# A change to a kernel

A Trainium2 kernel in Tile. Each change is traced through the code before it is run; then its result is given, and at the end why.

## The inputs

From the reference program:

~~~python
kernel_name = 'mk_gnn_resnorm_d2_gnn_r8_7fda78'
def setup_inputs(seed: int=0):
    np.random.seed(seed)
    _w = jnp.asarray
    def _rec_inputs():
        import jax
        import jax.numpy as jnp
        _gk = jax.random.key(seed)
        x = -0.0002117 + 1 * jax.random.normal(jax.random.fold_in(_gk, 1), (12500, 256), jnp.float32)
        src = jax.random.randint(jax.random.fold_in(_gk, 2), (200000,), 0, 12500, jnp.int32)
        dst = jax.random.randint(jax.random.fold_in(_gk, 3), (200000,), 0, 12500, jnp.int32)
        _o = jnp.argsort(dst, stable=True)
        src = src[_o]
        dst = dst[_o]
        return (x, src, dst)
    x, src, dst = _rec_inputs()
    def _L0_gnn_setup():
        import jax, jax.numpy as jnp
        import numpy as np
        N_NODES = 12500
        N_EDGES = 200000
        D = 256
        def _sage_layer(x, src, dst, inv_deg, W_self, W_neigh, b):
            agg = jax.ops.segment_sum(x[src], dst, num_segments=N_NODES)
            mean = agg * inv_deg[:, None]
            return x @ W_self + mean @ W_neigh + b
        key = jax.random.key(seed)
        ks = jax.random.split(key, 16)
        inp = {'features': jax.random.normal(ks[0], (N_NODES, D), dtype=jnp.float32), 'src': jax.random.randint(ks[1], (N_EDGES,), 0, N_NODES, dtype=jnp.int32), 'dst': jax.random.randint(ks[2], (N_EDGES,), 0, N_NODES, dtype=jnp.int32)}
        scale = 1.0 / np.sqrt(D)
        for i in range(3):
            inp[f'W{i}_self'] = jax.random.normal(ks[3 + 4 * i], (D, D), dtype=jnp.float32) * scale
            inp[f'W{i}_neigh'] = jax.random.normal(ks[4 + 4 * i], (D, D), dtype=jnp.float32) * scale
            inp[f'b{i}'] = jnp.zeros((D,), dtype=jnp.float32)
        return inp
    _L0_gnn_all = _L0_gnn_setup()
    _L0_gnn_in = {k: v for k, v in _L0_gnn_all.items() if k in ('W0_self', 'W0_neigh', 'b0', 'W1_self', 'W1_neigh', 'b1', 'W2_self', 'W2_neigh', 'b2')}
    del _L0_gnn_all
    def _L1_gnn_setup():
        import jax, jax.numpy as jnp
        import numpy as np
        N, D_DIM, K, R = (12500, 256, 4, 16)
        E_RAND = 200000
        ETA, LAM, C = (0.5, 0.1, 0.5)
        key = jax.random.key(seed)
        k1, k2, k3, k4 = jax.random.split(key, 4)
        Z = jax.random.normal(k1, (N, D_DIM), jnp.float32)
        U = jax.random.normal(k2, (K, D_DIM, R), jnp.float32) / np.float32(np.sqrt(D_DIM))
        Dmat = jax.random.normal(k3, (D_DIM, D_DIM), jnp.float32) / np.float32(np.sqrt(D_DIM))
        head_w = jnp.ones((K,), jnp.float32) / K
        rnd = jax.random.randint(k4, (2, E_RAND), 0, N)
        loops = jnp.stack([jnp.arange(N), jnp.arange(N)])
        edge_index = jnp.concatenate([rnd, loops], axis=1)
        return {'Z': Z, 'U': U, 'Dmat': Dmat, 'head_w': head_w, 'edge_index': edge_index}
    _L1_gnn_all = _L1_gnn_setup()
    _L1_gnn_in = {k: v for k, v in _L1_gnn_all.items() if k in ('U', 'Dmat', 'head_w')}
    del _L1_gnn_all
    return {'x': x, 'src': src, 'dst': dst, 'L0_gnn_W0_self': _L0_gnn_in['W0_self'], 'L0_gnn_W0_neigh': _L0_gnn_in['W0_neigh'], 'L0_gnn_b0': _L0_gnn_in['b0'], 'L0_gnn_W1_self': _L0_gnn_in['W1_self'], 'L0_gnn_W1_neigh': _L0_gnn_in['W1_neigh'], 'L0_gnn_b1': _L0_gnn_in['b1'], 'L0_gnn_W2_self': _L0_gnn_in['W2_self'], 'L0_gnn_W2_neigh': _L0_gnn_in['W2_neigh'], 'L0_gnn_b2': _L0_gnn_in['b2'], 'L1_gnn_U': _L1_gnn_in['U'], 'L1_gnn_Dmat': _L1_gnn_in['Dmat'], 'L1_gnn_head_w': _L1_gnn_in['head_w']}
~~~

## The kernel

This version passes the check below. Parts that the changes do not touch are left out, as marked.

~~~python
from contextlib import ExitStack
import concourse.bass as bass
import concourse.tile as tile
from concourse import mybir
from concourse.bass import ds
from concourse.masks import make_identity
from concourse._compat import with_exitstack
F32 = mybir.dt.float32
F32R = mybir.dt.float32r
BF16 = mybir.dt.bfloat16
I32 = mybir.dt.int32
U8 = mybir.dt.uint8
AF = mybir.ActivationFunctionType
OP = mybir.AluOpType
AX = mybir.AxisListType
PSUM = bass.MemoryType.PSUM
DRAM = bass.MemoryType.DRAM
SP = mybir.EngineType.SP
P = 128
NB = 125
TE = 125
GT = 14
GE = P * GT
XW = 264
PAD = 20000
# ... lines 26 to 37 stand in the diff
def tile_gnn_resnorm(
    ctx: ExitStack,
    tc: tile.TileContext,
    x: bass.AP,
    src: bass.AP,
    dst: bass.AP,
    w_self,
# ... lines 45 to 50 left out
):
    nc = tc.nc
    N, D = x.shape
    E = src.shape[0]
    K, _, R = u.shape
    KR = K * R
    DC = D // P
    NBLK = N // NB
    NG = -(-E // GE)
    L = len(w_self)
    AW = KR + K
    N0 = N - ND * P
    NQ = -(-N // P)
    NP = NQ * P
# ... lines 65 to 71 stand in the diff
    hs_d = [dram.tile([NP, 2 * D], F32, name=f"hs{l}_d") for l in range(L)]
    cnt_d = dram.tile([P, ND, NQ * P], U8, name="cnt_d")
    ends_d = dram.tile([N + P, 1], F32, name="ends_d")
    z_d = dram.tile([N, 2 * D], F32, name="z_d")
    zu_d = dram.tile([N, KR], F32, name="zu_d")
    rel_d = dram.tile([NG * GT, P], F32, name="rel_d")
# ... lines 78 to 86 stand in the diff
                   allow_small_or_imprecise_dtypes=True)
    npidx = const.tile([P, 1], F32, name="npidx")
    nc.vector.tensor_scalar_mul(npidx, pidx, -1.0)
    ones = const.tile([P, P], F32, name="ones")
    nc.vector.memset(ones, 1.0)
    eps_t = const.tile([P, 1], F32, name="eps_t")
    nc.vector.memset(eps_t, EPS)
    shrink = const.tile([P, 1], F32, name="shrink")
    nc.vector.memset(shrink, -0.05)
    def load_w(pool, ap, name, bufs=1):
# ... lines 97 to 99 left out
    def load_sage(pool, l):
        b = pool.tile([P, D], F32, name="b", bufs=2)
        nc.scalar.dma_start(b, bias[l][None, :].to_broadcast([P, D]))
        return load_w(pool, w_self[l], "ws", 2), load_w(pool, w_neigh[l], "wn", 2), b
    srcI = const.tile([P, NG, GT], I32, name="srcI")
    rel = const.tile([P, NG, GT], F32, name="rel")
    delta = const.tile([P, NG], F32, name="delta")
    starts = const.tile([1, NG], I32, name="starts")
    srel = const.tile([P, NGS, GT], F32, name="srel")
    sdelta = const.tile([P, NGS], F32, name="sdelta")
    sstarts = const.tile([1, NGS], I32, name="sstarts")
    mrel = const.tile([P, NM, GT], F32, name="mrel")
    mstarts = const.tile([1, NM], I32, name="mstarts")
    flag = const.tile([1, 1], I32, name="flag")
    calm = const.tile([1, 1], I32, name="calm")
    gz = const.tile([P, DC, D], F32, name="gz")
    gu = const.tile([KR, D], F32, name="gu")
    hmask = const.tile([KR, K], F32, name="hmask")
    with tc.tile_pool(name="prep", bufs=1) as prep, \
            tc.tile_pool(name="prep_ps", bufs=2, space=PSUM) as pps:
        dstI = prep.tile([P, NG, GT], I32, name="dstI")
        nc.vector.memset(dstI[:, NG - 1], PAD)
        nc.vector.memset(srcI[:, NG - 1], 0)
        last = (NG - 1) * GE
        full, rest = divmod(E - last, GT)
        EC = E // TE
        dall = prep.tile([TE, EC + SL], I32, name="dall")
        nc.vector.memset(dall[:, EC:], PAD)
        for t, ap, q in ((dstI, dst, nc.sync), (srcI, src, nc.scalar)):
            q.dma_start(t[:, :NG - 1], ap[:last].rearrange("(g p j) -> p g j", p=P, j=GT))
            q.dma_start(t[:full, NG - 1], ap[last:last + full * GT].rearrange("(p j) -> p j", j=GT))
            if rest:
                q.dma_start(t[full:full + 1, NG - 1, :rest], ap[E - rest:][None, :])
        nc.sync.dma_start(dall[:, :EC], dst.rearrange("(p j) -> p j", p=TE))
# ... lines 134 to 141 stand in the diff
        nc.vector.reduce_sum(vsum, viol, axis=AX.X)
        brow = prep.tile([1, NG], F32, name="brow")
        nc.vector.tensor_scalar(brow, dstI[0:1, :, 0], float(N - P), 0.0, op0=OP.min, op1=OP.max)
        nc.vector.memset(brow[:, 0:1], 0.0)
        nc.vector.tensor_copy(starts, brow)
        pb = pps.tile([P, NG], F32, name="pb", bufs=1)
        nc.tensor.matmul(pb, ones[0:1, :], brow, start=True, stop=True)
        base = prep.tile([P, NG], F32, name="base")
        nc.vector.tensor_copy(base, pb)
        nc.vector.memset(delta[:, 0:1], 0.0)
        nc.vector.tensor_sub(delta[:, 1:], base[:, 1:], base[:, :NG - 1])
        nc.vector.tensor_tensor(rel, dstI, base.unsqueeze(2).to_broadcast([P, NG, GT]), op=OP.subtract)
        srow = prep.tile([1, NGS], F32, name="srow")
        nc.vector.tensor_scalar_min(srow, brow[:, :NGS], float(N0 - P))
        nc.vector.tensor_copy(sstarts, srow)
        pb2 = pps.tile([P, NGS], F32, name="pb", bufs=1)
        nc.tensor.matmul(pb2, ones[0:1, :], srow, start=True, stop=True)
        sbase = prep.tile([P, NGS], F32, name="sbase")
        nc.vector.tensor_copy(sbase, pb2)
        nc.vector.memset(sdelta[:, 0:1], 0.0)
        nc.vector.tensor_sub(sdelta[:, 1:], sbase[:, 1:], sbase[:, :NGS - 1])
        nc.vector.tensor_tensor(srel, dstI[:, :NGS], sbase.unsqueeze(2).to_broadcast([P, NGS, GT]), op=OP.subtract)
        nc.vector.tensor_copy(mstarts, dstI[0:1, GD:, 0])
        mrow = prep.tile([1, NM], F32, name="mrow")
        nc.vector.tensor_copy(mrow, mstarts)
        pb3 = pps.tile([P, NM], F32, name="pb", bufs=1)
        nc.tensor.matmul(pb3, ones[0:1, :], mrow, start=True, stop=True)
        mbase = prep.tile([P, NM], F32, name="mbase")
# ... lines 170 to 179 stand in the diff
        gap = prep.tile([P, NG], F32, name="gap")
        nc.vector.tensor_scalar(gap, delta, float(P), None, op0=OP.is_gt)
        nc.vector.reduce_sum(bad[:, 1:2], gap, axis=AX.X)
        nc.vector.tensor_scalar(bad[:, 2:3], base[:, NG - 1:], float(N - P), None, op0=OP.is_lt)
        bads = prep.tile([P, 1], F32, name="bads")
# ... lines 185 to 191 stand in the diff
        uall = const.tile([P, DC, K, R], F32, name="uall")
        for c in range(DC):
            nc.scalar.dma_start(uall[:, c], u[:, c * P:(c + 1) * P, :].rearrange("k p r -> p k r"))
        hw = prep.tile([KR, K], F32, name="hw")
        nc.scalar.dma_start(hw, head_w[None, :].to_broadcast([KR, K]))
        gram = prep.tile([P, DC, D], F32, name="gram")
        for c in range(DC):
            pt = pps.tile([P, D], F32, name="pt")
            for j in range(DC):
                nc.tensor.matmul(pt, dm[:, j, c * P:(c + 1) * P], dm[:, j], start=j == 0, stop=j == DC - 1)
            nc.vector.tensor_copy(gram[:, c], pt)
        g1 = prep.tile([P, DC, D], F32, name="g1")
        for c in range(DC):
            pt = pps.tile([P, D], F32, name="pt")
            for k in range(DC):
                nc.tensor.matmul(pt, gram[:, k, c * P:(c + 1) * P], dm[:, k], start=k == 0, stop=k == DC - 1)
            nc.vector.tensor_sub(g1[:, c], dm[:, c], pt)
            nc.vector.tensor_scalar_mul(g1[:, c], g1[:, c], 0.5)
            nc.vector.tensor_add(g1[:, c, c * P:(c + 1) * P], g1[:, c, c * P:(c + 1) * P], ident)
        nc.vector.tensor_scalar_mul(gz, g1, 0.5)
        ptu = pps.tile([P, D], F32, name="pt")
# ... lines 213 to 215 left out
        hv = prep.tile([KR, K], F32, name="hv")
        nc.gpsimd.iota(hv, pattern=[[-R, K]], base=0, channel_multiplier=1,
                       allow_small_or_imprecise_dtypes=True)
        hge = prep.tile([KR, K], F32, name="hge")
        nc.vector.tensor_scalar(hge, hv, 0.0, None, op0=OP.is_ge)
        nc.vector.scalar_tensor_tensor(hmask, hv, float(R), hge, op0=OP.is_lt, op1=OP.mult)
        hmx = prep.tile([KR, 1], F32, name="hmx")
        nc.vector.tensor_reduce(hmx, hw, axis=AX.X, op=OP.max, negate=True)
        hex_ = prep.tile([KR, K], F32, name="hex_")
        nc.scalar.activation(hex_, hw, AF.Exp, bias=hmx)
        hsum = prep.tile([KR, 1], F32, name="hsum")
        nc.vector.reduce_sum(hsum, hex_, axis=AX.X)
        hrec = prep.tile([KR, 1], F32, name="hrec")
        nc.vector.reciprocal(hrec, hsum)
        hsel = prep.tile([KR, K], F32, name="hsel")
        hrow = prep.tile([KR, 1], F32, name="hrow")
        nc.vector.tensor_mul(hsel, hex_, hmask)
        nc.vector.reduce_sum(hrow, hsel, axis=AX.X)
        nc.vector.tensor_mul(hrow, hrow, hrec)
        nc.vector.tensor_scalar(gu, ptu[:KR, :], hrow, 0.5, op0=OP.mult, op1=OP.mult)
    def layernorm(wk, y, o):
        n = y.shape[0]
# ... lines 238 to 243 left out
        nc.vector.reciprocal(rs, rs)
        return nc.vector.tensor_scalar(o, y, mv[:, 0:1], rs, op0=OP.subtract, op1=OP.mult)
    def sage_own(wk, ps, wts, h, alone):
        n = h.shape[0]
        pt = ps.tile([P, 2, DC, n], F32, name="pT")
# ... lines 249 to 252 left out
        po = ps.tile([n, D], F32, name="pO")
# ... lines 254 to 264 left out
    def sage_post(wk, ps, l, wts, h, agg, inv, hn, xb):
        n = h.shape[0]
        pt, hT, po = sage_own(wk, ps, wts, h, False)
        mean = wk.tile([n, D], F32, name="mean")
        nc.scalar.activation(mean, agg, AF.Copy, scale=inv)
# ... lines 270 to 275 left out
    def project(wk, ps, zz, zu):
        n = zz.shape[0]
        pt = ps.tile([P, DC, n], F32, name="pT")
        for c in range(DC):
            nc.tensor.transpose(pt[:, c], zz[:, c * P:(c + 1) * P], ident[:n, :n])
        zT = wk.tile([P, DC, n], F32, name="zT")
        nc.vector.tensor_copy(zT, pt)
        pz = ps.tile([n, KR + D], F32, name="pT")
# ... lines 284 to 288 left out
        nc.scalar.activation(zz[:, D:], pz[:, KR:], AF.Copy)
        return nc.vector.tensor_copy(zu, pz[:, :KR])
    def attention_post(wk, ps, zz, acc, eps=1e-16, op=OP.add):
        n = zz.shape[0]
        den = wk.tile([n, K], F32, name="den")
        nc.vector.tensor_scalar(den, acc[:, KR:AW], eps, None, op0=op)
        nc.vector.reciprocal(den, den)
        ag = wk.tile([n, KR], F32, name="ag")
        nc.vector.tensor_mul(ag.rearrange("p (k r) -> p k r", r=R),
                             acc[:, :KR].rearrange("p (k r) -> p k r", r=R),
                             den.unsqueeze(2).to_broadcast([n, K, R]))
        pa = ps.tile([P, n], F32, name="pT")
        nc.tensor.transpose(pa[:KR], ag, ident[:n, :n])
        agT = wk.tile([KR, n], F32, name="agT")
        nc.scalar.activation(agT, pa[:KR], AF.Copy)
        pg = ps.tile([n, D], F32, name="pO")
# ... lines 305 to 310 left out
    def gather(dst_ap, table, idx):
        return nc.gpsimd.indirect_dma_start(
            out=dst_ap, out_offset=None, in_=table,
            in_offset=bass.IndirectOffsetOnAxis(ap=idx, axis=0))
    DATA = mybir.DependencyReason.DATA
    AFTER = mybir.DependencyInfo(mybir.DependencyClass.NoSync, DATA)
    DONE = mybir.DependencyInfo(mybir.DependencyClass.Sync, DATA)
    loads = [None]
    def group_rows(g, prior, how, first_of=starts):
        ins, (first,) = nc.values_load_multi_w_load_instructions(
            first_of[0:1, g:g + 1], engines=[SP], min_val=0, max_val=N - 1 if first_of is mstarts else N - P,
            skip_runtime_bounds_check_because="starts is held within 0 and N - P where it is made, mstarts has nodes")
        if prior is not None:
            for i in ins:
                tc.add_manual_dep(i.ins, prior.ins.name, how, reason="short-lived registers")
        return ds(first, P)
    def load_rows(t, table, g, first_of=starts):
        loads[0] = nc.sync.dma_start(t, table[group_rows(g, loads[0], AFTER, first_of), :])
    def store_rows(table, t, g, made, first_of=starts):
        nc.sync.dma_start(table[group_rows(g, made, DONE, first_of), :], t)
    def after(first, then):
        tc.add_manual_dep(then.ins, first.ins.name, AFTER, reason="the order of the work")
    steps = const.tile([P, P], F32, name="steps")
    nc.vector.tensor_scalar(steps, iota, -1.0, pidx, op0=OP.mult, op1=OP.add)
    def group_consts(cps, n=P):
        c = cps.tile([P, n], F32, name="gconst")
# ... lines 337 to 343 stand in the diff
    def carry(wk, pa, d, before):
        sh = wk.tile([P, P], F32, name="sh")
        nc.vector.tensor_scalar(sh, steps, d, None, op0=OP.is_equal)
        return nc.tensor.matmul(pa, sh, before, start=False, stop=True)
    def fast_sage():
        with ExitStack() as fx:
            wp = fx.enter_context(tc.tile_pool(name="sage_w", bufs=1))
            wk = fx.enter_context(tc.tile_pool(name="sage", bufs=2))
            cps = fx.enter_context(tc.tile_pool(name="sage_c", bufs=1, space=PSUM))
            ps = fx.enter_context(tc.tile_pool(name="sage_ps", bufs=1, space=PSUM))
            wts = [load_sage(wp, l) for l in range(2)]
            inv = wp.tile([P, NGS], F32, name="inv")
            invd = wp.tile([P, ND], F32, name="invd")
            top = wp.tile([P, K], F32, name="top")
# ... lines 358 to 364 stand in the diff
                m = min(P, NG * GT - a)
                pr = ps.tile([P, P], F32, name="pT")
                nc.tensor.transpose(pr[:m], rows2[:, a:a + m], ident)
                rt = wk.tile([P, P], F32, name="rt")
                nc.scalar.activation(rt[:m], pr[:m], AF.Copy)
                nc.sync.dma_start(rel_d[a:a + m, :], rt[:m])
            hq = [t.rearrange("(b p) c -> p b c", p=P) for t in hs_d]
            def clear(pool):
                zf = pool.tile([NP - N, 2 * D], F32, name="keys")
                nc.vector.memset(zf, 0.0)
                for t in hs_d:
                    nc.scalar.dma_start(t[N:, :], zf)
            def split(pool, psum, xt, hs):
                n, w = xt.shape[0], xt.shape[1]
                nc.scalar.activation(hs[:, 0], xt, AF.Copy)
                ph = psum.tile([n, w], F32, name="pc", bufs=2)
                nc.scalar.activation(ph, hs[:, 0].bitcast(F32), AF.Copy)
                return nc.vector.tensor_tensor(hs[:, 1], xt, ph, op=OP.subtract)
            def split_x(pool, psum, a, m):
                xt = wk.tile([P, D], F32, name="xb")
                nc.sync.dma_start(xt[:m], x[a:a + m, :])
                hs = pool.tile([P, 2, D], F32R, name="hs")
                split(pool, psum, xt[:m], hs[:m])
# ... lines 388 to 481 stand in the diff
                    nc.scalar.activation(hs[:, :D], po, AF.Relu)
                    hf = hs.bitcast(F32)
                    made = nc.vector.scalar_tensor_tensor(hs[:, D:], po, 0.0, hf[:, :D],
                                                          op0=OP.max, op1=OP.subtract)
                    put(hs_d[l + 1], hf, made)
                    return
                zu = wk.tile([P, KR], F32, name="zu")
                made = project(wk, ps, hn, zu)
                put(zu_d, zu, made)
                put(z_d, hn, made)
# ... lines 492 to 494 left out
                nc.vector.reduce_sum(nrm, sq.rearrange("p (k r) -> p k r", r=R), axis=AX.X)
                nc.vector.tensor_max(top, top, nrm)
            def sweeps(l, dk, dps):
                table = x if l == 0 else hd[l - 1]
                sg = SG if l else SG0
                sc = sg * P
                cq = cnt_d.rearrange("p k (b d) -> p k b d", d=P)
                for k0 in range(0, ND, sg):
                    assert len(whole) >= k0 + sg
                    px = [[dps.tile([P, 512], F32, name=f"px{f}{i}") for i in range(sc // 512)] for f in range(DC)]
                    for b in range(NQ):
                        if b % CB == 0:
                            c8 = dk.tile([P, sg, CB, P], U8, name="c8", bufs=3)
                            nc.sync.dma_start(c8, cq[:, k0:k0 + sg, b:b + CB])
                        if b % ZB == 0:
                            hz = dk.tile([P, ZB, 2 * D], F32, name="hz", bufs=3)
                            nc.sync.dma_start(hz, hq[l][:, b:b + ZB])
                        c32 = dk.tile([P, sc], F32R, name="c32", bufs=3)
                        nc.scalar.activation(c32.rearrange("p (k d) -> p k d", d=P), c8[:, :, b % CB], AF.Copy)
                        made = []
                        for f in range(DC):
                            for part in range(2):
                                a = part * D + f * P
                                for i in range(sc // 512):
                                    made.append(nc.tensor.matmul(
# ... lines 520 to 525 stand in the diff
                        for i in range(sc // 512):
                            nc.scalar.activation(aggT[:, f, i * 512:(i + 1) * 512], px[f][i], AF.Copy)
                    for d in range(sg):
                        at = N0 + (k0 + d) * P
                        rows = slice(at, at + P)
                        hb = wk.tile([P, D], F32, name="hb", bufs=3)
                        nc.sync.dma_start(hb, table[rows, :])
                        xb = None
                        if l == L - 1:
                            xb = wk.tile([P, D], F32, name="xb")
                            nc.sync.dma_start(xb, x[rows, :])
                        _, _, po = sage_own(wk, ps, wts[l], hb, True)
                        pn = ps.tile([P, D], F32, name="pO")
                        for c in range(DC):
                            nc.tensor.matmul(pn, aggT[:, c, d * P:(d + 1) * P], wts[l][1][:, c],
                                             start=c == 0, stop=c == DC - 1)
                        own = wk.tile([P, D], F32, name="own")
                        nc.scalar.activation(own, po, AF.Copy)
                        nc.vector.scalar_tensor_tensor(pn, pn, invd[:, k0 + d:k0 + d + 1], own,
                                                       op0=OP.mult, op1=OP.add)
                        hn = wk.tile([P, D if l < L - 1 else 2 * D], F32, name="hn")
                        sage_end(wk, l, wts[l], pn, hn[:, :D], xb)
                        def put(t, tile_, made):
                            nc.sync.dma_start(t[rows, :], tile_)
                        if l < L - 1:
                            put(hd[l], hn, None)
                        finish(l, hn, pn, put)
                        yield []
# ... lines 554 to 567 stand in the diff
                before, last = None, None
                if l and l + 1 < L:
                    wts.append(load_sage(wp, l + 1))
                with ExitStack() as lx:
                    done, formed, counted = 0, 0, 0
                    dk = lx.enter_context(tc.tile_pool(name="dense", bufs=2))
                    dps = lx.enter_context(tc.tile_pool(name="dense_ps", bufs=1, space=PSUM))
                    steps_ = sweeps(l, dk, dps)
# ... lines 576 to 582 stand in the diff
                        load_rows(hb, table, g, sstarts)
                        xb = None
                        if l == L - 1:
                            xb = wk.tile([P, D], F32, name="xb")
                            load_rows(xb, x, g, sstarts)
                        oh = onehot(wk, nodes, srel[:, g])
                        xg = wk.tile([P, GT, XW], F32, name="xg", bufs=3)
                        if l == 0:
                            nc.vector.memset(xg[:, :, D:W], 1.0)
                        for j in range(GT):
                            i = gather(xg[:, j, :D], table, srcI[:, g, j:j + 1])
                            if last is not None:
                                after(last, i)
                            last = i
                        pa = ps.tile([P, D + 1], F32, name="pA")
                        for j in range(GT):
                            end = nc.tensor.matmul(pa[:, :W], oh[:, j], xg[:, j, :W],
                                                   start=j == 0, stop=g == 0 and j == GT - 1)
                        if g:
                            end = carry(wk, pa[:, :W], sdelta[:, g:g + 1], before[:, :W])
                        if l == 0:
                            deg = wk.tile([P, 1], F32, name="deg")
                            nc.vector.tensor_scalar_max(deg, pa[:, D:], 1.0)
                            nc.vector.reciprocal(inv[:, g:g + 1], deg)
                        hn = wk.tile([P, D if l < L - 1 else 2 * D], F32, name="hn")
                        made, po = sage_post(wk, ps, l, wts[l], hb, pa[:, :D], inv[:, g:g + 1], hn[:, :D], xb)
                        before = wk.tile([P, D + 1], F32, name="agg")
                        nc.scalar.activation(before[:, :W], pa[:, :W], AF.Copy)
                        if l < L - 1:
# ... lines 612 to 639 stand in the diff
            pt = ps.tile([1, P], F32, name="pT")
            nc.tensor.transpose(pt, t1, ident)
            t2 = wp.tile([1, 1], F32, name="t2")
            nc.vector.reduce_max(t2, pt, axis=AX.X)
            nc.vector.tensor_scalar(calm, t2, SMAX, None, op0=OP.is_le)
    def fast_attention():
        loads[0] = None
        H = GT // 2
        with tc.tile_pool(name="att", bufs=2) as wk, \
                tc.tile_pool(name="att_c", bufs=1, space=PSUM) as cps, \
                tc.tile_pool(name="att_ps", bufs=2, space=PSUM) as ps:
            nodes = group_consts(cps)
            before = None
            for g in range(NG):
# ... lines 654 to 657 left out
                ohT = wk.tile([P, GT, P], F32, name="ohT", bufs=3)
                nc.sync.dma_start(ohT.rearrange("p j e -> p (j e)"),
                                  rel_d[g * GT:(g + 1) * GT, :].rearrange("j e -> (j e)")[None, :]
                                  .to_broadcast([P, GT * P]))
                zs = wk.tile([P, GT, KR], F32, name="zs", bufs=4)
                for j in range(GT):
                    gather(zs[:, j], zu_d, srcI[:, g, j:j + 1])
                oh = onehot(wk, nodes, rel[:, g])
                nc.scalar.activation(ohT, ohT, AF.Abs, bias=npidx)
                nc.scalar.activation(ohT, ohT, AF.Relu, scale=-1.0, bias=1.0)
                w = wk.tile([P, GT, AW], F32, name="w")
                for a in (0, H):
# ... lines 670 to 675 left out
                    nc.vector.reduce_sum(lg, wz.rearrange("p t (k r) -> p t k r", r=R), axis=AX.X)
                    nc.scalar.activation(wp, lg, AF.Exp, scale=0.25)
                    pe = ps.tile([P, H, K], F32, name="pE", bufs=1)
                    nc.scalar.activation(pe, wp, AF.Copy)
                    nc.vector.tensor_mul(wz.rearrange("p t (k r) -> p t k r", r=R),
                                         zg.rearrange("p t (k r) -> p t k r", r=R),
                                         pe.unsqueeze(3).to_broadcast([P, H, K, R]))
                pa = ps.tile([P, D], F32, name="pO")
                for j in range(GT):
                    nc.tensor.matmul(pa[:, :AW], oh[:, j], w[:, j],
                                     start=j == 0, stop=g == 0 and j == GT - 1)
# ... lines 687 to 689 left out
                nc.scalar.activation(acc, pa[:, :AW], AF.Copy)
                before = acc
                o, made = attention_post(wk, ps, zb, acc, 1e-30, OP.max)
                store_rows(out, o, g, made)
    NTE = E // TE
    agg_d = dram.tile([N + TE, D + 1], F32, name="agg_d")
    max_d = dram.tile([N + TE, K], F32, name="max_d")
    acc_d = dram.tile([N + TE, AW], F32, name="acc_d")
    tril = const.tile([TE, TE], F32, name="tril")
    nc.vector.tensor_scalar(tril, iota[:TE, :TE], pidx[:TE], None, op0=OP.is_lt)
    def fill(table, width, value):
        with tc.tile_pool(name="fill", bufs=1) as wk:
# ... lines 702 to 711 left out
    def same(wk, ps, di):
        df = wk.tile([TE, 1], F32, name="df")
        nc.vector.tensor_copy(df, di)
        pt = ps.tile([TE, TE], F32, name="pS")
        nc.tensor.transpose(pt, df.to_broadcast([TE, TE]), ident[:TE, :TE])
        s = wk.tile([TE, TE], F32, name="s")
        nc.vector.tensor_scalar(s, pt, df, None, op0=OP.is_equal)
# ... lines 719 to 721 left out
        nc.vector.reduce_max(dup, low, axis=AX.X)
        spare = wk.tile([TE, 1], F32, name="spare")
        nc.vector.scalar_tensor_tensor(spare, pidx[:TE], float(N), df, op0=OP.add, op1=OP.subtract)
        at = wk.tile([TE, 1], I32, name="at")
        nc.vector.scalar_tensor_tensor(at, spare, dup, df, op0=OP.mult, op1=OP.add)
# ... lines 727 to 741 left out
    def general_sage():
        for l in range(L):
            table = x if l == 0 else hd[l - 1]
            fill(agg_d, D + 1, 0.0)
            with tc.tile_pool(name="ge", bufs=1) as wk, tc.tile_pool(name="ge_ps", bufs=1, space=PSUM) as ps:
                with tc.For_i(0, NTE, 1) as i:
# ... lines 748 to 753 left out
                    s, at = same(wk, ps, di)
# ... lines 755 to 759 left out
            with tc.tile_pool(name="gn", bufs=1) as wk, tc.tile_pool(name="gn_ps", bufs=1, space=PSUM) as ps:
                wts = load_sage(wk, l)
                with tc.For_i(0, NBLK, 1) as i:
                    rows = ds(i * NB, NB)
# ... lines 764 to 771 left out
                    iv = wk.tile([NB, 1], F32, name="iv")
# ... lines 773 to 784 left out
    def general_attention():
        fill(max_d, K, -BIG)
        with tc.tile_pool(name="gm", bufs=1) as wk, tc.tile_pool(name="gm_ps", bufs=1, space=PSUM) as ps:
            with tc.For_i(0, NTE, 1) as i:
                si, di = edges(wk, i)
                _, lg = logits(wk, si, di)
                cur = wk.tile([TE, K], F32, name="cur")
                gather(cur, max_d, di[:, :1])
                s, at = same(wk, ps, di)
# ... lines 794 to 805 left out
        with tc.tile_pool(name="gs", bufs=1) as wk, tc.tile_pool(name="gs_ps", bufs=1, space=PSUM) as ps:
            with tc.For_i(0, NTE, 1) as i:
# ... lines 808 to 813 left out
                s, at = same(wk, ps, di)
# ... lines 815 to 825 left out
        with tc.tile_pool(name="go", bufs=1) as wk, tc.tile_pool(name="go_ps", bufs=1, space=PSUM) as ps:
            with tc.For_i(0, NBLK, 1) as i:
                rows = ds(i * NB, NB)
# ... lines 829 to 832 left out
                o, _ = attention_post(wk, ps, zb, ab)
                nc.sync.dma_start(out[rows, :], o)
    ok = nc.values_load(flag[0:1, 0:1], min_val=0, max_val=1)
# ... lines 836 to 869 left out
~~~

## The check

Each version is built for the chip and then run in the instruction-level simulator with its race detector on. The run must end, and the outputs must be finite and agree with the reference within bounds. A version can fail by a data race, a semaphore race, a deadlock, NaN or inf, wrong values, a read of memory that it has not written, or a refusal by the build. The simulator fills memory that was never written with NaN and refuses most reads of bytes that still belong to an earlier tile. Tile gives a tile its slot at its first write; tiles of one tag take their slots in the order in which the code first writes them, while other ready work may be reordered; a deadlock over slots is found when the kernel is built.

## Change 1, to the kernel above

~~~diff
--- before.py
+++ after.py
@@ -26,12 +26,13 @@
 BIG = 1.0e30
 ND = 32
 SG0, SG = 4, 8
-SL = 64
+NC = 4
+SL = 128
 SLACK = 704
 ZB = 2
 CB = 7
-NC = 4
-CP = 8
+CP = 4
+LAG = 7
 SMAX = 240.0
 EPS = 1e-5
 @with_exitstack
@@ -65,7 +66,9 @@
     NGS = -(-(E * N0 // N + SLACK) // GE)
     GD = (E * N0 // N - SLACK) // GE
     NM = NG - GD
-    assert NQ % CB == 0 and NQ % ZB == 0 and NC * NQ <= 512 and NGS < NG and ND % SG == 0 and SG % SG0 == 0
+    NU = ND // SG0
+    part_groups = [min(NM, -(-(E * (N0 + (u + 1) * SG0 * P) // N + SLACK - GD * GE) // GE)) for u in range(NU)]
+    assert NQ % CB == 0 and NQ % ZB == 0 and NC * NQ < 512 and N0 % NC == 0 and SL == P == SG0 * P // NC and NGS < NG and ND % SG == 0 and SG % SG0 == 0
     assert N % NB == 0 and E % TE == 0 and D == 2 * P and KR == 64 and N + P < PAD and L > 1
     dram = ctx.enter_context(tc.tile_pool(name="dram", bufs=1, space=DRAM))
     hd = [dram.tile([N, D], F32, name=f"h{l}_d") for l in range(L - 1)]
@@ -78,9 +81,9 @@
     const = ctx.enter_context(tc.tile_pool(name="const", bufs=1))
     ident = const.tile([P, P], F32, name="ident")
     make_identity(nc, ident)
-    longer = const.tile([P, 2 * P], F32, name="longer")
+    longer = const.tile([P, 512], F32, name="longer")
     iota = longer[:, :P]
-    nc.gpsimd.iota(longer, pattern=[[1, 2 * P]], base=0, channel_multiplier=0,
+    nc.gpsimd.iota(longer, pattern=[[1, 512]], base=0, channel_multiplier=0,
                    allow_small_or_imprecise_dtypes=True)
     pidx = const.tile([P, 1], F32, name="pidx")
     nc.gpsimd.iota(pidx, pattern=[[0, 1]], base=0, channel_multiplier=1,
@@ -134,8 +137,10 @@
         nc.sync.dma_start(dall[:TE - 1, EC:], bass.AP(dst.tensor, EC, [[EC, TE - 1], [1, SL]]))
         viol = prep.tile([TE, EC], F32, name="viol")
         nc.vector.tensor_tensor(viol, dall[:, :EC], dall[:, 1:EC + 1], op=OP.is_gt)
+        four = prep.tile([TE, EC + SL], I32, name="four")
+        nc.vector.tensor_scalar(four, dall, 2, None, op0=OP.logical_shift_right)
         many = prep.tile([TE, EC], F32, name="many")
-        nc.vector.tensor_tensor(many, dall[:, :EC], dall[:, SL:], op=OP.is_equal)
+        nc.vector.tensor_tensor(many, four[:, :EC], four[:, SL:], op=OP.is_equal)
         nc.vector.scalar_tensor_tensor(many, dall[:, :EC], float(N0), many, op0=OP.is_ge, op1=OP.mult)
         nc.vector.tensor_add(viol, viol, many)
         vsum = prep.tile([TE, 1], F32, name="vsum")
@@ -170,10 +175,16 @@
         nc.vector.tensor_copy(mbase, pb3)
         nc.vector.tensor_tensor(mrel, dstI[:, GD:], mbase.unsqueeze(2).to_broadcast([P, NM, GT]), op=OP.subtract)
         bad = prep.tile([P, 3], F32, name="bad")
-        outs = prep.tile([1, 2], F32, name="outs")
-        nc.vector.tensor_scalar(outs[:, 0:1], dstI[0:1, NGS:NGS + 1, 0], float(N0), None, op0=OP.is_lt)
-        nc.vector.tensor_scalar(outs[:, 1:2], mrow[:, 0:1], float(N0), None, op0=OP.is_ge)
-        nc.vector.tensor_add(outs[:, 0:1], outs[:, 0:1], outs[:, 1:2])
+        least = prep.tile([1, NM + 2], F32, name="least")
+        nc.vector.memset(least, 0.0)
+        for i, m in enumerate(part_groups):
+            if m < NM:
+                nc.vector.memset(least[:, m:m + 1], float(N0 + (i + 1) * SG0 * P))
+        nc.vector.tensor_tensor(least[:, :NM], mrow, least[:, :NM], op=OP.is_lt)
+        nc.vector.tensor_scalar(least[:, NM:NM + 1], dstI[0:1, NGS:NGS + 1, 0], float(N0), None, op0=OP.is_lt)
+        nc.vector.tensor_scalar(least[:, NM + 1:], mrow[:, 0:1], float(N0), None, op0=OP.is_ge)
+        outs = prep.tile([1, 1], F32, name="outs")
+        nc.vector.reduce_sum(outs, least, axis=AX.X)
         far = prep.tile([P, NG * GT], F32, name="far")
         nc.vector.tensor_scalar(far, rel.rearrange("p g j -> p (g j)"), float(P), None, op0=OP.is_ge)
         nc.vector.reduce_sum(bad[:, 0:1], far, axis=AX.X)
@@ -185,7 +196,7 @@
         nc.vector.reduce_sum(bads, bad, axis=AX.X)
         pv = pps.tile([1, 1], F32, name="pv", bufs=1)
         nc.tensor.matmul(pv, vsum, ones[:TE, 0:1], start=True, stop=False)
-        nc.tensor.matmul(pv, outs[:, 0:1], ones[0:1, 0:1], start=False, stop=False)
+        nc.tensor.matmul(pv, outs, ones[0:1, 0:1], start=False, stop=False)
         nc.tensor.matmul(pv, bads, ones[:, 0:1], start=False, stop=True)
         nc.vector.tensor_scalar(flag, pv, float(NG * GE - E), None, op0=OP.is_equal)
         dm = load_w(prep, dmat, "dm")
@@ -337,7 +348,7 @@
         nc.vector.tensor_copy(c, longer[:, :n])
         return c
     def onehot(wk, nodes, r, dt=F32, name="oh", op=OP.is_equal):
-        oh = wk.tile([P, GT, P], dt, name=name, bufs=2 if dt == F32 else 1)
+        oh = wk.tile([P, GT, P], dt, name=name)
         nc.vector.tensor_tensor(oh, r.unsqueeze(2).to_broadcast([P, GT, P]),
                                 nodes.unsqueeze(1).to_broadcast([P, GT, P]), op=op)
         return oh
@@ -358,7 +369,7 @@
             nc.vector.memset(top, 0.0)
             ones16 = wp.tile([P, 1], BF16, name="ones16")
             nc.vector.memset(ones16, 1.0)
-            span = group_consts(cps, 2 * P)
+            span = group_consts(cps, 512)
             nodes = span[:, :P]
             rows2 = rel.rearrange("p g j -> p (g j)")
             for a in range(0, NG * GT, P):
@@ -388,94 +399,81 @@
                 nc.sync.dma_start(hs_d[0][a:a + m, :], hs[:m].rearrange("p a d -> p (a d)").bitcast(F32))
             def row_ends(g):
                 oh = onehot(wk, nodes, mrel[:, g], BF16, "oh16", OP.is_le)
-                pn = ps.tile([P, D], F32, name="pO")
+                pn = ps.tile([1, P], F32, name="pO")
                 for j in range(GT):
-                    nc.tensor.matmul(pn[:, 0:1], oh[:, j], ones16, start=j == 0, stop=j == GT - 1)
-                num = wk.tile([P, 1], F32, name="num")
-                made = nc.vector.tensor_scalar(num, pn[:, 0:1], float((GD + g) * GE), None, op0=OP.add)
-                store_rows(ends_d, num, g, made, mstarts)
-            def inv_degrees(pool):
-                lo = pool.tile([P, ND], F32, name="lo_")
-                nc.sync.dma_start(lo, ends_d[N0 - 1:N - 1, :].rearrange("(d p) o -> p (d o)", p=P))
-                nc.sync.dma_start(invd, ends_d[N0:N, :].rearrange("(d p) o -> p (d o)", p=P))
-                nc.vector.tensor_sub(invd, invd, lo)
-                nc.vector.tensor_scalar_max(invd, invd, 1.0)
-                nc.vector.reciprocal(invd, invd)
-            TS = SG0 * P // (2 * P)
-            sources = src[:, None]
-            def load_edges(pool, s):
-                at = N0 + s * SG0 * P
-                lim = pool.tile([P, 2, TS, 2], F32, name="lim")
+                    nc.tensor.matmul(pn, ones16, oh[:, j], start=j == 0, stop=j == GT - 1)
+                num = wk.tile([1, P], F32, name="num")
+                made = nc.vector.tensor_scalar(num, pn, float((GD + g) * GE), None, op0=OP.add)
+                rows = group_rows(g, made, DONE, mstarts)
+                nc.sync.dma_start(ends_d[rows, :].rearrange("n o -> o n"), num)
+            sources, ends = src[:, None], dst[:, None]
+            held, whole, chain = [], [], [None]
+            def chained(first, last):
+                if chain[0] is not None:
+                    after(chain[0], first)
+                chain[0] = last
+            def load_edges(pool, u):
+                at = N0 + u * SG0 * P
+                lim = pool.tile([P, 1], F32, name="lim")
+                nc.sync.dma_start(lim, ends_d[at - 1:at - 1 + SG0 * P, :].rearrange("(i t) o -> i (t o)", t=NC)[:, 0:1])
+                nc.vector.tensor_scalar_min(lim, lim, float(E - SL))
+                org = pool.tile([P, 1], I32, name="org")
+                nc.vector.tensor_copy(org, lim)
+                el = pool.tile([P, 2, SL], I32, name="el")
+                gather(el[:, 0], sources, org)
+                gather(el[:, 1], ends, org)
+                iv = invd[:, u * SG0:(u + 1) * SG0]
+                prior = pool.tile([P, SG0], F32, name="prior")
+                for t, a in ((prior, at - 1), (iv, at)):
+                    nc.sync.dma_start(t, ends_d[a:a + SG0 * P, :].rearrange("(d p) o -> p (d o)", p=P))
+                nc.vector.tensor_sub(iv, iv, prior)
+                nc.vector.tensor_scalar_max(iv, iv, 1.0)
+                nc.vector.reciprocal(iv, iv)
+                yield
+                lead = pool.tile([P, 1], F32, name="lead")
+                nc.vector.tensor_scalar(lead, pidx, float(NC), float(at), op0=OP.mult, op1=OP.add)
+                part = pool.tile([P, 2, SL], I32, name="part")
+                nc.vector.tensor_scalar(part[:, 0], el[:, 0], P - 1, None, op0=OP.bitwise_and)
+                nc.vector.tensor_scalar(part[:, 1], el[:, 0], 7, None, op0=OP.logical_shift_right)
+                keys = pool.tile([P, 4, SL], F32, name="keys")
+                nc.vector.tensor_copy(keys[:, :2], part)
+                node, ok = keys[:, 2], keys[:, 3]
+                nc.vector.tensor_scalar(node, el[:, 1], lead, None, op0=OP.subtract)
+                nc.vector.tensor_scalar(ok, node, 0.0, None, op0=OP.is_ge)
+                nc.vector.scalar_tensor_tensor(ok, node, float(NC), ok, op0=OP.is_lt, op1=OP.mult)
+                nc.vector.scalar_tensor_tensor(node, keys[:, 1], float(NC), node, op0=OP.mult, op1=OP.add)
+                nc.vector.scalar_tensor_tensor(keys[:, 1], node, 1.0, ok, op0=OP.add, op1=OP.mult)
+                kt = pool.tile([P, 2, P], F32, name="kt", bufs=2)
+                pt = ps.tile([P, 2, P], F32, name="pT")
                 for i in range(2):
-                    nc.sync.dma_start(lim[:, i], ends_d[at - 1 + i:at - 1 + i + SG0 * P, :]
-                                      .rearrange("(m i t) o -> i m (t o)", i=P, t=2))
-                org = pool.tile([P, TS, 2], F32, name="org")
-                nc.vector.tensor_scalar_min(org, lim[:, 0], float(E - SL))
-                orgI = pool.tile([P, TS, 2], I32, name="orgI")
-                nc.vector.tensor_copy(orgI, org)
-                for i in range(2):
-                    nc.vector.tensor_sub(lim[:, i], lim[:, i], org)
-                el = pool.tile([P, TS, 2, SL], I32, name="el")
-                for m in range(TS):
-                    for q in range(2):
-                        gather(el[:, m, q], sources, orgI[:, m, q:q + 1])
-                yield
-                shape = [P, 2 * TS, SL]
-                place = iota[:, :SL].unsqueeze(1).to_broadcast(shape)
-                elm = el.rearrange("p m q j -> p (m q) j")
-                ok = pool.tile(shape, F32, name="ok")
-                ok2 = pool.tile(shape, F32, name="part")
-                for t, i, op in ((ok, 0, OP.is_ge), (ok2, 1, OP.is_lt)):
-                    nc.vector.tensor_tensor(t, place, lim[:, i].rearrange("p m q -> p (m q)").unsqueeze(2)
-                                            .to_broadcast(shape), op=op)
-                nc.vector.tensor_mul(ok, ok, ok2)
-                part = pool.tile(shape, I32, name="part")
-                keys = pool.tile([P, 2, 2 * TS, SL], F32, name="keys")
-                nc.vector.tensor_scalar(part, elm, P - 1, None, op0=OP.bitwise_and)
-                nc.vector.tensor_copy(keys[:, 0], part)
-                part = pool.tile(shape, I32, name="part")
-                nc.vector.tensor_scalar(part, elm, 7, None, op0=OP.logical_shift_right)
-                nc.vector.tensor_copy(keys[:, 1], part)
-                kv, okv = [t.rearrange("p (m q) j -> p m q j", q=2) for t in (keys[:, 1], ok)]
-                for q in range(2):
-                    nc.vector.scalar_tensor_tensor(kv[:, :, q], kv[:, :, q], 1.0 + q * NQ, okv[:, :, q],
-                                                   op0=OP.add, op1=OP.mult)
-                kt = pool.tile([P, TS, 2, P], F32, name="kt", bufs=2)
-                for m in range(TS):
-                    pt = ps.tile([P, 2, P], F32, name="pT")
-                    for i in range(2):
-                        nc.tensor.transpose(pt[:, i], keys[:, i, 2 * m:2 * m + 2].rearrange("p q j -> p (q j)"), ident)
-                    nc.scalar.activation(kt[:, m], pt, AF.Copy)
+                    nc.tensor.transpose(pt[:, i], keys[:, i], ident)
+                nc.scalar.activation(kt, pt, AF.Copy)
                 held.append(kt)
-            def build(pool, psum, s):
-                for _ in load_edges(pool, s):
+            def build(pool, psum, u):
+                for _ in load_edges(pool, u):
                     yield
                 kt = held.pop(0)
-                for m in range(TS):
-                    for i0 in range(0, P, CP):
-                        ka = [kt[:, m, i, i0:i0 + CP].unsqueeze(2) for i in range(2)]
-                        oa = pool.tile([P, CP, P], BF16, name="oa", bufs=2)
-                        nc.vector.tensor_tensor(oa, ka[0].to_broadcast([P, CP, P]),
-                                                span[:, :P].unsqueeze(1).to_broadcast([P, CP, P]), op=OP.is_equal)
-                        ob = pool.tile([P, CP, 2 * NQ], BF16, name="ob", bufs=2)
-                        nc.vector.tensor_tensor(ob, ka[1].to_broadcast([P, CP, 2 * NQ]),
-                                                span[:, 1:2 * NQ + 1].unsqueeze(1).to_broadcast([P, CP, 2 * NQ]),
+                for i0 in range(0, P, CP):
+                    oa = pool.tile([P, CP, P], BF16, name="oa", bufs=2)
+                    ob = pool.tile([P, CP, NQ * NC], BF16, name="ob", bufs=2)
+                    for i, t, first in ((0, oa, 0), (1, ob, 1)):
+                        nc.vector.tensor_tensor(t, kt[:, i, i0:i0 + CP].unsqueeze(2).to_broadcast(t.shape),
+                                                span[:, first:first + t.shape[2]].unsqueeze(1).to_broadcast(t.shape),
                                                 op=OP.is_equal)
-                        if i0 % (P // 2) == 0:
+                    for i in range(CP):
+                        d = (i0 + i) * NC % P
+                        if d == 0:
                             win = pool.tile([P, NQ, P], U8, name="win", bufs=2)
-                        for i in range(0, CP, NC // 2):
-                            pc = psum.tile([P, NC, NQ], F32, name="pc", bufs=2)
-                            for n in range(NC // 2):
-                                nc.tensor.matmul(pc[:, 2 * n:2 * n + 2].rearrange("p n b -> p (n b)"),
-                                                 oa[:, i + n], ob[:, i + n], start=True, stop=True)
-                            d = 2 * (i0 % (P // 2) + i)
-                            nc.scalar.activation(win[:, :, d:d + NC].rearrange("p b d -> p d b"), pc, AF.Copy)
-                            yield
-                        if (i0 + CP) % (P // 2) == 0:
-                            k = s * SG0 + 2 * m + i0 // (P // 2)
+                        pc = psum.tile([P, NQ, NC], F32, name="pc", bufs=2)
+                        mm = nc.tensor.matmul(pc.rearrange("p b d -> p (b d)"), oa[:, i], ob[:, i],
+                                              start=True, stop=True)
+                        chained(mm, mm)
+                        nc.scalar.activation(win[:, :, d:d + NC], pc, AF.Copy)
+                        yield
+                        if d + NC == P:
+                            k = u * SG0 + (i0 + i) * NC // P
                             nc.scalar.dma_start(cnt_d[:, k], win.rearrange("p b d -> p (b d)"))
                             whole.append(k)
-            held, whole = [], []
             def finish(l, hn, po, put):
                 if l < L - 1:
                     hs = wk.tile([P, 2 * D], F32R, name="hs")
@@ -520,6 +518,7 @@
                                         px[f][i], hz[:, b % ZB, a:a + P].bitcast(F32R),
                                         c32[:, i * 512:(i + 1) * 512],
                                         start=b == 0 and part == 0, stop=b == NQ - 1 and part == 1))
+                        chained(made[0], made[-1])
                         yield made
                     aggT = dk.tile([P, DC, sc], F32, name="aggT", bufs=1)
                     for f in range(DC):
@@ -554,14 +553,16 @@
             STEPS = ND // SG * (NQ + SG)
             STEPS0 = ND // SG0 * (NQ + SG0)
             PER = SG0 * P // NC + 1
-            BUILDS = ND // SG0 * PER + 1
-            G1, GB = 9, 54
+            BUILDS = NU * PER + 1
+            G1, GB = 7, 54
             def due(l, g):
                 if l:
-                    return STEPS * (g + 1) // (NGS - 1)
-                return max(0, STEPS0 * (g + 1 - G1) // (NGS - 1 - G1))
+                    return min(STEPS, STEPS * (g + 1) // (NGS - LAG))
+                return min(STEPS0, max(0, STEPS0 * (g + 1 - G1) // (NGS - LAG - G1)))
             def built(g):
-                return max(0, BUILDS * (g - 1) // (GB - 2)) if g < GB - 1 else BUILDS
+                if g < G1:
+                    return (PER + 1) * (g + 1) // G1
+                return min(BUILDS, PER + 1 + (BUILDS - PER - 1) * (g + 1 - G1) // (GB - G1))
             for l in range(L):
                 table = x if l == 0 else hd[l - 1]
                 W = D + 1 if l == 0 else D
@@ -576,7 +577,7 @@
                     if l == 0:
                         tk = lx.enter_context(tc.tile_pool(name="tabs", bufs=1))
                         clear(tk)
-                        forming = (0 for s in range(ND // SG0) for _ in build(tk, dps, s))
+                        forming = (0 for u in range(NU) for _ in build(tk, dps, u))
                         xrows = list(range(0, N, P))
                     for g in range(NGS):
                         hb = wk.tile([P, D], F32, name="hb", bufs=3)
@@ -612,28 +613,27 @@
                             store_rows(hd[l], hn, g, made, sstarts)
                         finish(l, hn, po, lambda t, tile_, made: store_rows(t, tile_, g, made, sstarts))
                         if l == 0:
-                            for _ in range(12 if g == 0 else 2):
+                            for _ in range(8 if g == 0 else 2):
                                 if counted < NM:
                                     row_ends(counted)
                                     counted += 1
-                                    if counted == NM:
-                                        inv_degrees(tk)
                             for _ in range(13):
                                 if xrows:
                                     a = xrows.pop(0)
                                     split_x(tk, dps, a, min(P, N - a))
-                        first = True
                         todo, more = due(l, g) - done, built(g) - formed if l == 0 else 0
-                        for i in range(max(todo, more)):
-                            for _ in range((i + 1) * more // max(todo, more) - i * more // max(todo, more)):
+                        if l == 0:
+                            assert counted >= part_groups[min(NU - 1, (formed + more) // PER)]
+                        n = max(todo, more)
+                        for i in range(n):
+                            for _ in range((i + 1) * more // n - i * more // n):
                                 next(forming, None)
                                 formed += 1
-                            if (i + 1) * todo // max(todo, more) > i * todo // max(todo, more):
+                            if (i + 1) * todo // n > i * todo // n:
                                 made = next(steps_, None)
                                 done += 1
-                                if made and first:
+                                if made and i == 0:
                                     after(end, made[0])
-                                    first = False
                     assert next(steps_, None) is None and (l or next(forming, None) is None)
             t1 = wp.tile([P, 1], F32, name="t1")
             nc.vector.reduce_max(t1, top, axis=AX.X)
~~~

### Trace

1. The diff, hunk by hunk.
 - Constants: `SL` 128, `CP` 4, `LAG` 7; `NC` moves.
 - Adds `NU` and `part_groups`, and alters the asserts.
 - `longer` grows to [P,512] (const pool).
 - New `four` in prep; `many` now compares quads of nodes.
 - `outs` becomes `least` [1,NM+2] plus a sum; `pv`'s operand follows.
 - `onehot` drops to the pool's default bufs; tag `oh16` goes from 1 to 2.
 - `span` is 512 wide (one PSUM bank).
 - `row_ends` makes a [1,P] row in `pO`; `inv_degrees` is removed.
 - `load_edges`/`build` are rewritten: tags `lim, org, el, prior, lead, part, keys, kt, oa, ob, win, pc`.
 - `chained` adds scheduling edges.
 - `due`, `built`, `G1` and the interleaving loop change.

2. Constants. N=12500, E=200000, N0=8404, NG=112, NGS=ceil(135168/1792)=76, GD=133760//1792=74, NM=38, NQ=98, NU=8. The asserts hold: 4·98=392<512, 8404%4=0, 128=128=4·128/4. `part_groups` is ceil((2560+8192(u+1))/1792) = 6, 11, 16, 20, 25, 29, 34, 38. The last is 68096/1792=38 exactly, so no index exceeds NM.

3. Prep. `four` covers all of `dall`, whose tail is memset to PAD and then filled by DMA, so no unwritten byte is read. PAD>>2=5000 matches no quad (largest is 3124). Equality at distance 128 means that a quad has more than 128 edges; the mean is 64, so `many` stays 0 on this data. N0 is a multiple of 4, so `is_ge` does not cut a quad.

4. `least`. All 40 columns are memset to 0, then columns 6, 11, …, 34 get 8404+512(i+1). `tensor_tensor(least[:, :NM], mrow, least[:, :NM], op=OP.is_lt)` works in place at identical positions; untouched columns compare mrow<0 and give 0. Columns 38 and 39 take the old two tests. The tightest is column 6: group 80 starts at edge 143360, and node 8916 is expected at 142656, a margin of 704 against a deviation near 202. If it did trip, `flag` would choose the general path, which is still correct. `pv` gets [1,1] by [1,1].

5. `row_ends`. `nc.tensor.matmul(pn, ones16, oh[:, j], ...)` has stationary [P,1] and moving [P,128], both bf16, so out[0,n] is the count of edges with rel<=n. That is the former column, turned into a row. `num` [1,P] is stored to 128 contiguous rows of `ends_d` through the rearranged slice. Successive groups overlap and the later one must win; both are writes of one DRAM tile, so Tile's dependency tracking orders them. `group_rows(g, made, DONE, mstarts)` keeps the register ordering that `store_rows` had. Rows reach at most N-1+128 < N+P.

6. Does an early read of `ends_d` find final values? For u it reads nodes at-1 to at+511. The loop gives `counted`=8 at g=0, 10 at g=1, 20 at g=6, 34 at g=13, and 38 from g=15. `built(0)`=130//7=18, index 0, needs 6. `built(6)`=130, index 1, needs 11. At g=13 `built`=130+903·7//47=264, index 2, needs 16. From g=15 all are counted. `least` certifies that group m begins past the last node of u, so no later group alters those ends. Node N0-1 is covered by mrow[0]<N0, and the gap test bars holes. Later overlapping stores are ordered behind the reads as write-after-read. Closed.

7. `load_edges` indices. `lim[i]` is the end of node at+4i-1, the first edge of quad i. It is clamped to 199872, so a 128-element read ends at E. Each of two gathers fills [128,128] of `el`; both halves are written before use. `node = el[:,1]-lead` lies in 0..3 for the quad's own edges, and `ok` masks the rest, including earlier edges drawn in by the clamp. Then `node` = 4·(src>>7)+n, computed before `keys[:, 1]` is overwritten with (node+1)·ok. Keys run 1..392, with 0 for none. All four slices of `keys` are written. Values stay far below 2^24.

8. `build`. After the transposes `kt[slot, i, quad]` has edge slots on partitions. `oa` matches span[:, 0:128]; `ob` matches span[:, 1:393], inside 512. Each compare has one SBUF and one PSUM input, and the Trainium skill's PSUM page allows at most one PSUM tensor input to VectorE. The matmul yields out[src&127, 4b+n], 392 fp32 = 1568 B, within a bank, and `pc` is [P,98,4] in that order. `d=(i0+i)*4%128` walks 0,4,…,124; at quads 31, 63, 95, 127 the window goes to `cnt_d[:, k]` with k=4u+quad//32. `(i0+i)*NC // P` agrees. 32 quads fill every column of `win`.

9. Is a table swept before it is built? Each u gives 1+128=129 yields; the fourth `whole.append(k)` comes on the next resume, the 130th. `built(6)`=130 gives len(whole)=4 (and starts u=1). `due(0,6)`=0 and `due(0,7)`=816//62=13, so the first sweep at g=7 passes its assert. The second starts at step 103, in g=14 (92 steps done after g=13); it needs 259 formed, and 264 already are. In general sweep u begins about 7.75u groups after g=6 and its build ends about 6.7u after, so the lead widens. `built(53)`=1033 exhausts `forming`.

10. The sweeps that start at G1=7 also need `hs_d[0]`. `split_x` runs 13 a group: 91 after g=6, and 98 are done during g=7, ahead of the sweep steps in code order. `clear` writes the padding rows. So this closes too.

11. Ends of loops. Layer 0 has 8·(98+4)=816 steps, reached at g=68. Later layers have 4·(98+8)=424, also at g=68. With nothing left n=0 and the range is empty, so no division occurs. The closing asserts hold.

12. `invd`. Removing `inv_degrees` leaves the whole tile to `load_edges`: the eight u write columns 4u..4u+3, and in layer 0 sweep k0=4u reads only those, later. The `ends_d` reads stay within N rows.

13. Could the chain deadlock? Every `after` edge points forward in code order, PE to PE. `i == 0` sometimes omits `after(end, made[0])`, but that is a NoSync order of work, not a data edge. Each same-tag reuse of `pT`, `pc`, `keys`, `kt` and `win` comes after the last use of the slot's earlier holder in code order; with `pO` in `sweeps` the matmuls into `pn` come before the read of `po` into `own` in code order, but that read does not depend on them; each generator step finishes with `pT` before returning. No cycle forms.

14. Space. PSUM at layer 0: span 1, pT/pO/pA 3, px 2, pc 2 = 8 banks; layers 1 and 2: 1+3+4=8. Widening span to 2048 B keeps one bank. In SBUF `oh16` adds 3584 B, `longer` 1024 and `num` about 1 KiB, while `oa` gives back 2048, `kt` 2048 and `ok` 1024. The net is small; the whole total cannot be formed from printed lines.

15. Weighing. No fault was found. The riskiest access is the early read of `ends_d` in `load_edges`, closed by `assert counted >= part_groups[...]` together with `least`. Remaining doubt sits on the rearranged dynamic store and the unseen space total. The forecast is a pass.

Verdict before the run: it passes the check (chance of passing: 85 in 100).

### Result

The version passed the check. It also gave the right result on a Trainium2 chip.

## Why change 1 passed

A near version read memory that it had not written, or went out of bounds:

~~~text
RuntimeError: Attempt to read data for sbuf tensor invd_289 (id: 67) accessed memory that's potentially conflicting with
  - dall_110 (line 129, id: 28)
~~~

From that version to this one:

~~~diff
--- before.py
+++ after.py
@@ -407,11 +407,4 @@
                 rows = group_rows(g, made, DONE, mstarts)
                 nc.sync.dma_start(ends_d[rows, :].rearrange("n o -> o n"), num)
-            def inv_degrees(pool):
-                lo = pool.tile([P, ND], F32, name="lo_")
-                nc.sync.dma_start(lo, ends_d[N0 - 1:N - 1, :].rearrange("(d p) o -> p (d o)", p=P))
-                nc.sync.dma_start(invd, ends_d[N0:N, :].rearrange("(d p) o -> p (d o)", p=P))
-                nc.vector.tensor_sub(invd, invd, lo)
-                nc.vector.tensor_scalar_max(invd, invd, 1.0)
-                nc.vector.reciprocal(invd, invd)
             sources, ends = src[:, None], dst[:, None]
             held, whole, chain = [], [], [None]
@@ -430,4 +423,11 @@
                 gather(el[:, 0], sources, org)
                 gather(el[:, 1], ends, org)
+                iv = invd[:, u * SG0:(u + 1) * SG0]
+                prior = pool.tile([P, SG0], F32, name="prior")
+                for t, a in ((prior, at - 1), (iv, at)):
+                    nc.sync.dma_start(t, ends_d[a:a + SG0 * P, :].rearrange("(d p) o -> p (d o)", p=P))
+                nc.vector.tensor_sub(iv, iv, prior)
+                nc.vector.tensor_scalar_max(iv, iv, 1.0)
+                nc.vector.reciprocal(iv, iv)
                 yield
                 lead = pool.tile([P, 1], F32, name="lead")
@@ -618,6 +618,4 @@
                                     row_ends(counted)
                                     counted += 1
-                                    if counted == NM:
-                                        inv_degrees(tk)
                             for _ in range(13):
                                 if xrows:
~~~

The easiest break is `invd`, the per-node scale that the sweeps read while they overlap the counting. After 98 count steps the 99th step of `sweeps` executes `invd[:, k0 + d:k0 + d + 1]`. `due(0,13)` is 816·7//62 = 92 and `due(0,14)` is 816·8//62 = 105, so that read is traced in g=14.

The near version wrote `invd` only in `inv_degrees`, at `counted == NM`: 8+2g = 38, so g=15. The read stood ahead of its write in code order, and no dependency could supply the data. The message fits: the read of `invd_289` met bytes still recorded as `dall_110`, a tile of the closed `prep` pool. It names no reading instruction, but in the printed code the only other reads of `invd` are those inside `inv_degrees`, which follow its own DMA into the tile.

Here `load_edges` fills `iv = invd[:, u * SG0:(u + 1) * SG0]` before its first `yield`, at g=0 for u=0. The sweep over those columns comes later and `assert len(whole) >= k0 + sg` ties it to that build. `part_groups` and `least` make the ends it reads final.

The kernel before the change kept `inv_degrees` safely: 12+2g reached 38 at g=13, while step 99 fell in g=17.

The deciding rule, a write traced before the read, comes from the code and the message.

The trace in hindsight. Steps 9 and 12 decided it: step 12 gives `invd` columns 4u..4u+3 to `load_edges`, and step 9 places each sweep after its build. Recounted, their figures hold: 130, 264, 259, 92 and 1033. One wording is too wide: step 13's "Every `after` edge" being "PE to PE" leaves out `after(last, i)`, which orders gathers; those edges also point forward in code order, so its conclusion stands. Step 12 says "later" without the group numbers; it did not see that a writer waiting for all 38 groups would arrive at g=15, after the read in g=14. Step 15 ranked the early `ends_d` read above it. Step 14 rested on a space total that the printed lines cannot give. The pass settles that doubt and, on the simulator and the chip run, the transposed store of `num`.

To carry over. When a change starts consumers earlier or slows a counter that triggers a one-off producer, compute the trip of the first read and of the write; the write must be traced first.
